# A change to a kernel

A Trainium2 kernel in raw Bass. Each change is traced through the code before it is run; then its result is given, and at the end why.

## The inputs

From the reference program:

~~~python
kernel_name = 'mk_adaln_d1_jaxref_r4_33bfbf'
_drawn_inputs = setup_inputs
def setup_inputs(seed: int=0):
    np.random.seed(seed)
    _w = jnp.asarray
    def _L0_attn_setup():
        import jax, jax.numpy as jnp
        import numpy as np
        EPS = 1.1920929e-07
        def _rms(x):
            return x * jax.lax.rsqrt(jnp.mean(x * x, axis=-1, keepdims=True) + EPS)
        key = jax.random.key(seed)
        k0, k1, k2, k3 = jax.random.split(key, 4)
        B, S, D, DFF = (4, 512, 512, 2048)
        x = jax.random.normal(k0, (B, S, D), dtype=jnp.float32)
        w_qkv = jax.random.normal(k1, (3 * D, D), dtype=jnp.float32) * 0.02
        w_swiglu = jax.random.normal(k2, (2 * DFF, D), dtype=jnp.float32) * 0.02
        w_out = jax.random.normal(k3, (D, DFF), dtype=jnp.float32) * 0.02
        return {'x': x, 'w_qkv': w_qkv, 'w_swiglu': w_swiglu, 'w_out': w_out}
    _L0_attn_in = _L0_attn_setup()
    def _L0_ffn_setup():
        import jax, jax.numpy as jnp
        import numpy as np
        K = 2
        def gelu(v):
            return jax.nn.gelu(v, approximate=False)
        key = jax.random.key(seed)
        ks = jax.random.split(key, 10)
        B, S, D, H, E = (4, 512, 512, 256, 8)
        SH = 2 * H
        u = lambda k_, shape, b: jax.random.uniform(k_, shape, jnp.float32, -b, b)
        return {'x': jax.random.normal(ks[0], (B, S, D), jnp.float32), 'gate_w': u(ks[1], (D, E), 1.0 / D), 'w1': u(ks[2], (E, D, H), 1.0 / D), 'b1': u(ks[3], (E, H), 1.0 / np.sqrt(D)), 'w2': u(ks[4], (E, H, D), 1.0 / H), 'b2': u(ks[5], (E, D), 1.0 / np.sqrt(H)), 'shared_w1': u(ks[6], (D, SH), 1.0 / D), 'shared_b1': u(ks[7], (SH,), 1.0 / np.sqrt(D)), 'shared_w2': u(ks[8], (SH, D), 1.0 / SH), 'shared_b2': u(ks[9], (D,), 1.0 / np.sqrt(SH))}
    _L0_ffn_in = _L0_ffn_setup()
    _L0_c = _w((lambda *s: np.random.randn(*s).astype(np.float32) * 0.05)(2, 512))
    _L0_wmod = _w((lambda *s: np.random.randn(*s).astype(np.float32) * 0.05)(512, 6 * 512) * 512 ** (-0.5))
    _d = {'L0_attn_x': _L0_attn_in['x'], 'L0_attn_w_qkv': _L0_attn_in['w_qkv'], 'L0_attn_w_swiglu': _L0_attn_in['w_swiglu'], 'L0_attn_w_out': _L0_attn_in['w_out'], 'L0_ffn_gate_w': _L0_ffn_in['gate_w'], 'L0_ffn_w1': _L0_ffn_in['w1'], 'L0_ffn_b1': _L0_ffn_in['b1'], 'L0_ffn_w2': _L0_ffn_in['w2'], 'L0_ffn_b2': _L0_ffn_in['b2'], 'L0_ffn_shared_w1': _L0_ffn_in['shared_w1'], 'L0_ffn_shared_b1': _L0_ffn_in['shared_b1'], 'L0_ffn_shared_w2': _L0_ffn_in['shared_w2'], 'L0_ffn_shared_b2': _L0_ffn_in['shared_b2'], 'L0_c': _L0_c, 'L0_wmod': _L0_wmod}
    _x0 = _d['L0_attn_x']
    _d['L0_attn_x'] = jax.random.normal(jax.random.fold_in(jax.random.key(seed), 1), (2, 2048, 512), dtype=_x0.dtype)
    del _x0
    return _d
def setup_inputs(seed=0):
    import zlib
    import numpy as np
    out = dict(_drawn_inputs(seed))
    spreads = {}
    factors = {'L0_attn_w_qkv': 8.0,
     'L0_attn_w_swiglu': 8.0,
     'L0_attn_w_out': 8.0,
     'L0_ffn_gate_w': 170.887,
     'L0_ffn_w1': 200.0,
     'L0_ffn_b1': 200.0,
     'L0_ffn_w2': 187.852,
     'L0_ffn_b2': 200.0,
     'L0_ffn_shared_w1': 200.0,
     'L0_ffn_shared_b1': 200.0,
     'L0_ffn_shared_w2': 200.0,
     'L0_ffn_shared_b2': 200.0}
    for name, (base, spread) in spreads.items():
        noise = np.random.default_rng([zlib.crc32(name.encode()), seed]).standard_normal(out[name].shape)
        drawn = base * np.exp(spread * noise) if base else spread * noise
        out[name] = jnp.asarray(drawn.astype(out[name].dtype))
    for name, factor in factors.items():
        out[name] = (out[name] * factor).astype(out[name].dtype)
    return out
~~~

## The kernel

This version passes the check below. Parts that the changes do not touch are left out, as marked.

~~~python
from collections import namedtuple
from contextlib import ExitStack
import math
import concourse.bass as bass
from concourse import mybir
F32 = mybir.dt.float32
F32R = mybir.dt.float32r
I32 = mybir.dt.int32
U32 = mybir.dt.uint32
ALU = mybir.AluOpType
ACT = mybir.ActivationFunctionType
AX_X = mybir.AxisListType.X
P = 128
# ... lines 14 to 22 left out
KB = 1024
# ... lines 24 to 27 left out
def build(nc, x_tok, c, wmod, w_qkv, w_swi, w_sh, w_exp, b1s, b1r, b2p, b2s, gate_w, ident, tri, rank, tokid, ebase,
          thr, jota, steps, dues, jcol_in, list0, zrows, out):
    N, D = x_tok.shape
    NT = N // TT
    NC = D // P
    NB_SEQ = c.shape[1] // NC
    T_SEQ = NT // NB_SEQ
    E = gate_w.shape[1] // NC
# ... lines 36 to 47 left out
    NSLOT = (2 * N + E * (P - 1)) // P
# ... lines 49 to 67 left out
    with ctx:
        def at(name, kb, shape, dt=F32):
            return nc.alloc_sbuf_tensor_at(name, shape, dt, offset=BASE + int(kb * KB))
        def sem(name):
            return ctx.enter_context(nc.semaphore(name))
        def sems(suffix, names):
            return namedtuple("Sems", names)(*[sem(f"{n}_{suffix}") for n in names.split()])
# ... lines 75 to 92 left out
        tab_f = at("tab_f", 24, [P, 4, NSLOT])
# ... lines 94 to 126 left out
        rows_t = [at(f"rows_t{i}", k, [P, D]) for i, k in enumerate((156, 158, 160, 162, 176, 178, 136, 138))]
        NR_0 = 4
        NR = len(rows_t)
        o_t = [at(f"o_t{i}", k, [P, D]) for i, k in enumerate((164, 166, 168, 170, 180, 182, 128, 130, 132, 134))]
        NO = len(o_t)
        gb_row = at("gb_row", 174, [P, D])
        gT_hi = at("gT_hi", 184, [P, 2, H], F32R)
        gT_lo = at("gT_lo", 186, [P, 2, H], F32R)
        p_t = [at(f"p_t{i}", 188 + 2 * i, [P, D]) for i in range(2)]
        u_t = at("u_t", 200, [P, 2, H])
        gl_t = at("gl_t", 202, [P, 2, H])
        small = [204 * KB]
        def sm(name, shape, dt=F32):
            n = 4
            for s in shape[1:]:
                n *= s
            t = nc.alloc_sbuf_tensor_at(name, shape, dt, offset=BASE + small[0])
            small[0] += (n + 31) // 32 * 32
            assert small[0] <= SIZE
            return t
        lblk = at("lblk", 204, [NSLOT, P, 2])
# ... lines 148 to 154 stand in the diff
        tab_at = small[0]
        tab = nc.alloc_sbuf_tensor_at("tab", [P, 2, NSLOT], I32, offset=BASE + tab_at)
        c_t = sm("c_t", [P, NC * NB_SEQ])
        c_e = sm("c_e", [P, NC * NB_SEQ])
        stat_a = sm("stat_a", [P, 2, NSUB, 6])
        mv_a = sm("mv_a", [P, 2, NSUB, 2])
        rs_a = sm("rs_a", [P, 2, NSUB])
        ss_a = sm("ss_a", [P, 2, NSUB])
        r_pair = sm("r_pair", [P, 2, NSUB, 2])
        r2_a = sm("r2_a", [P, 2, NSUB])
        ms_a = sm("ms_a", [P, 2, 2])
        sd_a = sm("sd_a", [P, 2, 2])
        rk_a = sm("rk_a", [P, 2, 2])
        u_a = sm("u_a", [P, 2])
        a_a = sm("a_a", [P, 2])
        y0_a = sm("y0_a", [P, 2])
        b_a = sm("b_a", [P, 2])
        eps_t = sm("eps_t", [P, 3])
        eps_ln, eps_rms, seed_shift = eps_t[:, 0:1], eps_t[:, 1:2], eps_t[:, 2:3]
        gw_t = sm("gw_t", [P, NC * E])
        rank_t = sm("rank_t", [P, E])
        tokid_t = sm("tokid_t", [P, NT * NSUB])
        assert small[0] >= tab_at + 2 * NSLOT * 4
        ebase_t = sm("ebase_t", [P, E])
        b1s_t = sm("b1s_t", [P, NB_S])
        stat = sm("stat", [P, NSUB, 6])
        mv = sm("mv", [P, NSUB, 2])
        var_t = sm("var_t", [P, NSUB])
        half_t = sm("half_t", [P, NSUB], I32)
        rstd = sm("rstd", [P, NSUB])
        sqv = sm("sqv", [P, NSUB])
        prev = sm("prev", [P, NSUB, E])
        lg, eq, top1, lg2, top2, mask, slot_f = [
            at(n, 198 + i / 8, [P, NSUB, E]) for i, n in enumerate(("lg", "eq", "top1", "lg2", "top2", "mask", "slot_f"))]
# ... lines 189 to 195 stand in the diff
        lg_rows = at("lg_rows", 196, [E, TT])
        nt_e = sm("nt_e", [P, E])
        cum_e = sm("cum_e", [P, E])
        bank = [ctx.enter_context(nc.psum_tensor(f"bank{i}", [P, TT], F32)) for i in range(8)]
        b_qk, b_x = bank[6], bank[7]
        const_in, c_in, turn_in = sem("const_in"), sem("c_in"), sem("turn_in")
        wmod_in = [sem(f"wmod_in{v}") for v in range(3)]
        raw_in = [sem(f"raw_in{i}") for i in range(4)]
        raw_sw = [sem("raw_sw0"), sem("raw_sw1")]
        w_hi_ok, w_ok = sem("w_hi_ok"), sem("w_ok")
        set_ok = sem("set_ok")
        c_exp, c_silu = sem("c_exp"), sem("c_silu")
        mod_mm, mod_row, gain_ok, shift_ok = [sem(n) for n in ("mod_mm", "mod_row", "gain_ok", "shift_ok")]
        mod_st = sem("mod_st")
        xa_in, x_in, r_in = sem("xa_in"), sem("x_in"), sem("r_in")
        r_st, x1_st, out_st = sem("r_st"), sem("x1_st"), sem("out_st")
        xh_ok, xl_ok = sem("xh_ok"), sem("xl_ok")
        y_st, hT_st, pad_st = sem("y_st"), sem("hT_st"), sem("pad_st")
        hr_st = sem("hr_st")
        a = sems("first", "h_ok sq_ok r_ok tr_ok hi_ok lo_ok mm ms_ok seed_ok rk_ok we_ok kv_ok cum den_ok sum_ok rec_ok y_ok")
        act_chain, pool_chain, dve_chain = sem("act_chain"), sem("pool_chain"), sem("dve_chain")
        ffn = {p: sems(p, "up act_ok s_ok sh_ok sl_ok dn ev_ok") for p in "bcs"}
        bc_in, r0_ok = sem("bc_in"), sem("r0_ok")
        n2 = sems("norm_2", "h_ok x1_ok tr_ok hT_ok logit_mm rows_ok lt_mm d_ok th_ok mask_ok rk_mm pos_ok gt_ok gt_tr gr_ok "
                         "cnt_mm tab_ok")
        lst_st = sem("lst_st")
        b_in, tb_in, gs_in = sem("b_in"), sem("tb_in"), sem("gs_in")
        b2_ok, g_st = sem("b2_ok"), sem("g_st")
# ... lines 224 to 229 stand in the diff
        rt = sems("routed", "tr_ok xh_ok xl_ok up u1_ok u_ok gl_ok gt_ok gh_ok gl_lo dn og_ok gr_ok o_ok")
        PASS = {"b": 0, "c": 1, "s": 2}
        def ch(t, m):
            return t[:, m * TT:(m + 1) * TT]
        def rows(t):
            return t[:, :].rearrange("p (c n) -> p c n", c=NC)
        def tokens(dram, t):
            return dram[t * TT:(t + 1) * TT, :].rearrange("(g p) d -> p g d", p=P)
        def piece_of(i):
            if i < B0:
                return w_qkv[i], w_blk[:, 1 + i, 0, :], w_blk[:, 1 + i, 1, :], SWI_W
            if i < S0:
                j = i - B0
                p = place(j % NB)
                return w_swi[j], w_blk[:, p, 0, :], w_blk[:, p, 1, :], SWI_W
            if i < R0:
                j = i - S0
                return w_sh[j], w_shr[:, j, 0, :], w_shr[:, j, 1, :], MOE_W
            e, part = (i - R0) // 2, (i - R0) % 2
            n = H if part == 0 else D
            at_ = E_PLACE[e] * KB // 4 + part * 2 * MOE_W
# ... lines 251 to 253 left out
        def norm_bank(u):
            return b_x if u < LAST else bank[6]
        block = ctx.enter_context(nc.Block())
        @block.sync
        def _(sp):
# ... lines 259 to 282 left out
            for dst, src in ((ident_t, ident), (tri_t, tri)):
# ... lines 284 to 323 left out
            def load_bcast(dst, v, q):
                sp.dma_start(dst[:, :], mod_dram[v, q:q + 1, :].broadcast_to([P, D])).then_inc(bc_in, 16)
# ... lines 326 to 368 left out
            def load_gain(q):
                sp.dma_start(gbs_t[q][:, :], mod_dram[V_GB, q:q + 1, :].broadcast_to([P, D])).then_inc(gs_in, 16)
# ... lines 371 to 381 left out
            for q in range(NB_SEQ):
                if q == 0:
                    sp.wait_ge(y_st, 16 * NG)
                    for dst, src in ((thr_t, thr), (jota_t, jota)):
                        sp.dma_start(dst[:, :], src).then_inc(tb_in, 16)
                    sp.dma_start(steps_t[:, :, :], steps.rearrange("p (k e) -> p k e", k=2)).then_inc(tb_in, 16)
                for t in range(T_SEQ * q, T_SEQ * (q + 1)):
                    if t >= 1:
                        second_norm_out(t - 1)
                    if t == T_SEQ * q:
                        load_bcast(cb1, V_CB, q)
                        load_bcast(sbb, V_SB, q)
                        load_bcast(gb_t, V_GB, q)
                        sp.dma_start(gbb[:, :], b2s.broadcast_to([P, D])).then_inc(bc_in, 16)
                    if t >= 2:
                        gates_out(t - 2)
                    if t >= 1:
                        hT_out(t - 1)
                    nxt = ("c", t + 2) if t + 2 < NT else ("s", t + 2 - NT)
                    next_x(*nxt)
            sp.wait_ge(ffn["c"].s_ok, NB * NT)
            load_gain(0)
            sp.wait_ge(ffn["c"].ev_ok, NSUB * NT)
            sp.dma_start(b2_raw[:, :], b2p).then_inc(b_in, 16)
            gates_in(0)
            second_norm_out(LAST)
            sp.dma_start(jcol[:, :], jcol_in).then_inc(tb_in, 16)
            for t in range(NT):
                if t == 1:
# ... lines 411 to 421 stand in the diff
                    next_x("s", t + 2)
                if t == LAST:
                    sp.wait_ge(xl_ok, NC * NT * 3)
                    sp.dma_start(b1r_t[:, :], b1r).then_inc(b_in, 16)
                sp.wait_ge(ffn["s"].ev_ok, NSUB * (t + 1))
                sp.dma_start(tokens(out, t), r_t[:, :, :]).then_inc(out_st, 16)
# ... lines 428 to 433 stand in the diff
                        due = sp.value_load(due_t[0:1, d - 1, j:j + 1], min_val=16, max_val=16 * NSLOT)
                        sp.wait_ge(sc_st[(j - d) % NA], due)
                        sp.sem_inc(settled)
                if j >= NA:
                    sp.wait_ge(sc_st[j % NA], 16 * (j // NA))
                sp.sem_inc(sc_go)
            for s, n in ((y_st, 16 * NG), (pad_st, 32), (mod_st, 16 * (2 * NB_SEQ + 4)), (hT_st, 16 * NT), (x1_st, 16 * NT), (r_st, 16 * NT), (g_st, 16 * NT),
                         (out_st, 16 * NT)):
                sp.wait_ge(s, n)
            for k in range(NA):
                sp.wait_ge(sc_st[k], 16 * ((NSLOT + NA - 1 - k) // NA))
        @block.gpsimd
        def _(pool):
            def split_piece(i):
                _, hi, lo, n = piece_of(i)
                if i < SP_PIECES:
                    pool.wait_ge(raw_in[i % 2], 16 * (i // 2))
                else:
                    pool.wait_ge(raw_sw[i % 2], 16 * ((i - SP_PIECES) // 2 + 1))
                src = raw[i % 2][:, 0:n] if i < S0 else raw_4[i % 2][:, :]
                if i >= R0:
# ... lines 455 to 515 left out
            def scatter(j):
# ... lines 517 to 521 left out
                pool.indirect_dma_start(
                    out, bass.IndirectOffsetOnAxis(ap=ids_t[:, j:j + 1], axis=0), o_t[j % NO][:, :], None,
                    compute_op=ALU.add).then_inc(sc_st[j % NA], 16)
            pool.wait_ge(n2.tab_ok, 1)
            pool.wait_ge(lst_st, 16 * 2 * NSUB * NT)
            pool.indirect_dma_start(
                lblk[:, :, :].rearrange("p r w -> p (r w)"), None, list_dram.rearrange("(b r) w -> b (r w)", r=P),
# ... lines 529 to 555 left out
        def _(pe):
# ... lines 557 to 577 left out
            def turn_group(g):
# ... lines 579 to 583 left out
                for m in range(NC):
                    ins = nc.tensor.transpose(bank_h[:, m * P:(m + 1) * P], xr[:, g % (2 * NSUB), m * P:(m + 1) * P],
                                              ident_t[:, :])
# ... lines 587 to 606 left out
            def sums(g):
# ... lines 608 to 614 left out
                for m in range(NC):
                    at_ = slice(m * P, (m + 1) * P)
                    ins = nc.tensor.transpose(bank_e[:, at_], e_t[g % 2][:, at_], ident_t[:, :])
# ... lines 618 to 649 left out
            def up2(p, t, s):
# ... lines 651 to 654 left out
                first = NC * (NT * PASS[p] + t) if s == 0 else None
                for half in range(2):
# ... lines 657 to 660 left out
                    from_x(bank[4 + o % 3][:, :], w, half * QKV_W, first if half == 0 else None).then_inc(f.up, 1)
# ... lines 662 to 668 left out
            def down(p, t, s, w, col, nb):
# ... lines 670 to 672 left out
                for g in range(NSUB):
# ... lines 674 to 681 left out
                    last = s == nb - 1
                    ins = by_tokens(bank[g][:, :], s_hi[:, k, g * P:(g + 1) * P], s_lo[:, k, g * P:(g + 1) * P],
                                    w, col, s == 0, last and p != "s")
                    if last and p == "s":
# ... lines 686 to 691 left out
            def rows_to_hT(u, g):
# ... lines 693 to 695 left out
                for m in range(NC):
                    ins = nc.tensor.transpose(norm_bank(u)[:, m * P:(m + 1) * P], hrow[:, g, m * P:(m + 1) * P], ident_t[:, :])
# ... lines 698 to 704 left out
            def logits_to_tokens(u):
                pe.wait_ge(n2.rows_ok, u + 1)
                for s in range(NSUB):
                    ins = nc.tensor.transpose(norm_bank(u)[:, s * E:(s + 1) * E], lg_rows[:, s * P:(s + 1) * P],
                                              ident_t[0:E, 0:E])
# ... lines 710 to 715 left out
            def gates_to_rows(u):
                pe.wait_ge(n2.gt_ok, u + 1)
                for s in range(NSUB):
                    ins = nc.tensor.transpose(norm_bank(u)[0:64, s * P:(s + 1) * P], gtok[:, s, :], ident_t[:, :])
# ... lines 720 to 749 left out
            def slot_rows(j):
# ... lines 751 to 753 left out
                for m in range(NC):
                    ins = nc.tensor.transpose(bank_x[j % 2][:, m * P:(m + 1) * P], rows_t[j % NR][:, m * P:(m + 1) * P],
                                              ident_t[:, :])
# ... lines 757 to 770 left out
            def slot_turn(j):
# ... lines 772 to 776 left out
                for m in range(HC):
                    ins = nc.tensor.transpose(bank_g[j % 2][:, m * P:(m + 1) * P], gl_t[:, j % 2, m * P:(m + 1) * P],
                                              ident_t[:, :])
# ... lines 780 to 797 left out
            def shared_tile(t):
                for s in range(NB_S + 2):
# ... lines 800 to 807 left out
                    if (t, s) == (0, 1):
                        logits_to_tokens(LAST - 1)
                    if (t, s) == (1, 3):
                        ranks_of(LAST - 1)
                    if (t, s) == (2, 2):
                        gates_to_rows(LAST - 1)
                    if (t, s) in ((0, 4), (0, 5), (1, 0), (1, 1)):
                        rows_to_hT(LAST, (4, 5, 0, 1).index(s))
                    if (t, s) == (1, 4):
                        logits(LAST)
                    if (t, s) == (2, 0):
                        logits_to_tokens(LAST)
                    if (t, s) == (2, 5):
                        ranks_of(LAST)
                    if (t, s) == (3, 4):
                        gates_to_rows(LAST)
                        pe.wait_ge(n2.gr_ok, LAST)
                        nc.tensor.matmul(b_x[:, 0:E], mean_w[:, :], prev[:, 0, :], start=True,
                                         stop=True).then_inc(n2.cnt_mm, 1)
                    if (t, s) == (5, 3):
                        pe.wait_ge(lb_in, 16)
# ... lines 829 to 834 stand in the diff
                    pe.wait_ge(n2.tab_ok, 1)
                    at_e = [expert(j) for j in range(3)]
                shared_tile(t)
            slot_up(0, at_e[0])
            slot_rows(2)
            slot_up(1, at_e[1])
            slot_turn(0)
            for j in range(NSLOT):
                if j + 3 < NSLOT:
                    slot_rows(j + 3)
                if j + 2 < NSLOT:
                    slot_up(j + 2, at_e[j + 2])
                if j + 1 < NSLOT:
                    slot_turn(j + 1)
                slot_down(j, at_e[j])
                if j + 3 < NSLOT:
                    at_e.append(expert(j + 3))
        @block.scalar
        def _(act):
            act.wait_ge(c_in, 16)
            nc.scalar.preload_act_table_set(EXP_LN_SET)
            nc.scalar.activation(c_e[:, :], c_t[:, :], ACT.Exp, scale=-1.0).then_inc(c_exp, 1)
            n_chain = [0]
            def then(ins):
                n_chain[0] += 1
                ins.then_inc(act_chain, 1)
                act.wait_ge(act_chain, n_chain[0])
# ... lines 862 to 1080 left out
        def _(dve):
# ... lines 1082 to 1086 left out
            def then(ins):
                n_chain[0] += 1
                ins.then_inc(dve_chain, 1)
                dve.wait_ge(dve_chain, n_chain[0])
            dve.wait_ge(c_exp, 1)
            then(nc.vector.tensor_scalar(c_e[:, :], c_e[:, :], 1.0, None, ALU.add))
# ... lines 1093 to 1095 left out
            nc.vector.tensor_copy(c_b[:, :, :], c_t[:, :].rearrange("p (k o) -> p k o", o=1).broadcast_to(
                [P, NC * NB_SEQ, P])).then_inc(c_silu, 1)
            def rsqrt(dst, var, half, tmp_):
                then(nc.vector.tensor_scalar(half, var.bitcast(I32), 1, None, ALU.logical_shift_right))
                then(nc.vector.tensor_scalar(dst.bitcast(I32), half, -1.0, float(RSQRT_MAGIC), ALU.mult, ALU.add))
                for _ in range(3):
# ... lines 1102 to 1104 left out
                    then(nc.vector.scalar_tensor_tensor(out=dst, in0=tmp_, scalar=1.5, in1=dst, op0=ALU.add,
# ... lines 1106 to 1115 left out
            def take_gain(q):
                dve.wait_ge(mod_mm, 1 + 2 * q)
                nc.vector.tensor_scalar(gain_a[q][:, :], bank[2 * q][:, :], 1.0, None, ALU.add).then_inc(gain_ok, 1)
# ... lines 1119 to 1121 left out
            def deviations(t):
# ... lines 1123 to 1125 left out
                then(nc.vector.tensor_scalar(var_t[:, :], mv_a[:, t % 2, :, 1], LN_EPS, None, ALU.add))
                rsqrt(rs_a[:, t % 2, :], var_t[:, :], half_t[:, :], sqv[:, :])
            def norm(g):
# ... lines 1129 to 1135 left out
                nc.vector.scalar_tensor_tensor(out=row, in0=row, scalar=rs_a[:, t % 2, n:n + 1], in1=shift_a[q][:, :],
                                               op0=ALU.mult, op1=ALU.add).then_inc(a.h_ok, 1)
            def roots(t):
                dve.wait_ge(a.sq_ok, NSUB * (t + 1))
                pair = r_pair[:, t % 2, :, :]
                then(nc.vector.tensor_scalar(var_t[:, :], ss_a[:, t % 2, :], 1.0 / D, RMS_EPS, ALU.mult, ALU.add))
# ... lines 1142 to 1150 left out
            def scales(g):
# ... lines 1152 to 1154 left out
                then(nc.vector.tensor_scalar(u_a[:, :], ms_a[:, g % 2, :], r2_a[:, t % 2, n:n + 1], RMS_EPS, ALU.mult,
                                             ALU.add))
# ... lines 1157 to 1162 left out
                nc.vector.scalar_tensor_tensor(out=rk_a[:, g % 2, :], in0=b_a[:, :], scalar=1.5, in1=y0_a[:, :],
                                               op0=ALU.add, op1=ALU.mult).then_inc(a.rk_ok, 1)
# ... lines 1165 to 1175 left out
            def denominator(g):
                dve.wait_ge(a.cum, 3 * g + 1)
                dve.wait_ge(a.den_ok, g)
                if g % G_SEQ == 0:
                    then(nc.vector.tensor_scalar(W_t[g % 2][:, :], bank[0][:, :], W_EPS, None, ALU.add))
                else:
                    sum_before = in_chunks(W_t[(g - 1) % 2])[:, :, P - 1:P].broadcast_to([P, NC, P])
                    then(nc.vector.tensor_tensor(in_chunks(W_t[g % 2]), in_chunks(bank[0]), sum_before, ALU.add))
                dve.wait_ge(a.cum, 3 * g + 2)
                nc.vector.scalar_tensor_tensor(out=den_t[g % 2][:, :], in0=bank[1][:, :], scalar=1.0, in1=W_t[g % 2][:, :],
                                               op0=ALU.add, op1=ALU.mult).then_inc(a.den_ok, 1)
# ... lines 1187 to 1251 left out
            def token_stats():
# ... lines 1253 to 1258 left out
                then(nc.vector.tensor_scalar(var_t[:, :], mv[:, :, 1], LN_EPS, None, ALU.add))
                then(nc.vector.tensor_scalar(half_t[:, :], var_t[:, :].bitcast(I32), 1, None, ALU.logical_shift_right))
                then(nc.vector.tensor_scalar(rstd[:, :].bitcast(I32), half_t[:, :], -1.0, float(RSQRT_MAGIC),
                                             ALU.mult, ALU.add))
                for _ in range(3):
# ... lines 1264 to 1266 left out
                    then(nc.vector.scalar_tensor_tensor(out=rstd[:, :], in0=sqv[:, :], scalar=1.5, in1=rstd[:, :],
                                                        op0=ALU.add, op1=ALU.mult))
            def fix_gain(t, sign):
                then(nc.vector.tensor_scalar(sign[:, :], t[:, :], 0.0, 2.0, ALU.is_ge, ALU.mult))
# ... lines 1271 to 1281 left out
            def rows_for_c(q):
                dve.wait_ge(bc_in, 16 * (10 + 4 * q))
                fix_gain(gb_t, tmp[0])
                then(nc.vector.tensor_scalar(cb1[:, :], cb1[:, :], 1.0, None, ALU.add))
                then(nc.vector.tensor_tensor(gbb[:, :], gbb[:, :], gb_t[:, :], ALU.mult))
            def first_residual(t, g):
# ... lines 1288 to 1291 left out
                then(nc.vector.tensor_tensor(r_t[:, g, :], r_t[:, g, :], b1_t[:, :], ALU.add))
                nc.vector.tensor_tensor(r_t[:, g, :], r_t[:, g, :], z[:, :], ALU.add).then_inc(r0_ok, 1)
            def gain_and_add(f, t, gain):
                before = n_chain[0]
                for g in range(NSUB + 1):
# ... lines 1297 to 1302 left out
                    if g >= 1:
                        dve.wait_ge(dve_chain, before + g)
                        nc.vector.tensor_tensor(r_t[:, g - 1, :], r_t[:, g - 1, :], tmp[(g - 1) % 2][:, :],
                                                ALU.add).then_inc(f.ev_ok, 1)
# ... lines 1307 to 1313 left out
            def second_norm(u, g):
# ... lines 1315 to 1320 left out
                nc.vector.tensor_tensor(h, h, sbb[:, :], ALU.add).then_inc(n2.h_ok, 1)
                nc.vector.tensor_tensor(r_t[:, g, :], r_t[:, g, :], gbb[:, :], ALU.add).then_inc(n2.x1_ok, 1)
            def wide(t):
                return t[:, :].rearrange("p (s o) -> p s o", o=1).broadcast_to([P, NSUB, E])
            ranks = rank_t[:, :].rearrange("p (o e) -> p o e", o=1).broadcast_to([P, NSUB, E])
            bases = ebase_t[:, :].rearrange("p (o e) -> p o e", o=1).broadcast_to([P, NSUB, E])
            def first_max(onehot, src, top):
                then(nc.vector.reduce_max(top[:, :], src[:, :, :], axis=AX_X))
                then(nc.vector.tensor_tensor(eq[:, :, :], src[:, :, :], wide(top), ALU.is_equal))
                then(nc.vector.tensor_tensor(eq[:, :, :], eq[:, :, :], ranks, ALU.mult))
                then(nc.vector.reduce_max(fst[:, :], eq[:, :, :], axis=AX_X))
                then(nc.vector.tensor_tensor(onehot[:, :, :], eq[:, :, :], wide(fst), ALU.is_equal))
            def gating(u):
# ... lines 1334 to 1337 left out
                then(nc.vector.scalar_tensor_tensor(out=lg2[:, :, :], in0=top1[:, :, :], scalar=-3.0e38,
                                                    in1=lg[:, :, :], op0=ALU.mult, op1=ALU.add))
                first_max(top2, lg2, m2)
                nc.vector.tensor_tensor(m1[:, :], m1[:, :], m2[:, :], ALU.subtract).then_inc(n2.d_ok, 1)
                if u > 0:
                    then(nc.vector.tensor_tensor(prev[:, 0, :], prev[:, 3, :], mask[:, 3, :], ALU.add))
                then(nc.vector.tensor_tensor(mask[:, :, :], top1[:, :, :], top2[:, :, :], ALU.add))
                for s in range(1, NSUB):
                    ins = nc.vector.tensor_tensor(prev[:, s, :], prev[:, s - 1, :], mask[:, s - 1, :], ALU.add)
# ... lines 1347 to 1349 left out
            def positions(u):
                dve.wait_ge(n2.rk_mm, u + 1)
                then(nc.vector.tensor_tensor(slot_f[:, :, :],
                                             norm_bank(u)[:, 0:NSUB * E].rearrange("p (s e) -> p s e", s=NSUB),
                                             bases, ALU.add))
# ... lines 1355 to 1359 left out
                for k, onehot in enumerate((top1, top2)):
# ... lines 1361 to 1363 left out
                    then(nc.vector.tensor_scalar(pay[:, :, k, 1], th[:, :], 0.5 if k == 0 else -0.5, 0.5, ALU.mult,
                                                 ALU.add))
                nc.vector.tensor_copy(pos[:, :], at_.rearrange("p s k -> p (s k)")).then_inc(n2.pos_ok, 1)
            def gates(u):
                if u > 0:
                    dve.wait_ge(n2.gt_tr, u)
                for k, onehot in enumerate((top1, top2)):
                    gate = pay[:, :, k, 1:2].broadcast_to([P, NSUB, E])
                    then(nc.vector.tensor_tensor(onehot[:, :, :], onehot[:, :, :], gate, ALU.mult))
                then(nc.vector.tensor_tensor(top1[:, :, :], top1[:, :, :], top2[:, :, :], ALU.add))
                then(nc.vector.tensor_copy(gtok[:, :, 0:E].bitcast(F32R), top1[:, :, :]))
                nc.vector.tensor_copy(gtok[:, :, 32:32 + E], gtok[:, :, 0:E])
                nc.vector.tensor_tensor(gtok[:, :, E:2 * E], top1[:, :, :], gtok[:, :, 0:E],
                                        ALU.subtract).then_inc(n2.gt_ok, 1)
            def hooks_c(t, s):
                if t == 0 and s == 0:
                    nc.vector.memset(gtok[:, :, :], 0.0)
                if t >= 2 and s == 0:
                    gating(t - 2)
                if t >= 2 and s == 2:
                    positions(t - 2)
                    gates(t - 2)
                if t >= 1 and s == 0:
                    token_stats()
                if t == 1 and s == 0:
                    rows_for_c(0)
                if t - 1 == T_SEQ and s == 0:
                    rows_for_c(1)
                if t >= 1 and 1 <= s <= NSUB:
                    second_norm(t - 1, s - 1)
# ... lines 1394 to 1400 stand in the diff
                then(nc.vector.reduce_sum(nt_e[:, :], tab_c[:, :, :], axis=AX_X))
                then(nc.vector.tensor_scalar(nt_e[:, :], nt_e[:, :], 1.0, None, ALU.max))
                then(nc.vector.tensor_tensor_scan(cum_e[:, :], nt_e[:, :], nt_e[:, :], 0.0, ALU.add, ALU.bypass))
                ends = cum_e[:, :].rearrange("p (o e) -> p o e", o=1).broadcast_to([P, NSLOT, E])
                sizes = nt_e[:, :].rearrange("p (o e) -> p o e", o=1).broadcast_to([P, NSLOT, E])
                then(nc.vector.tensor_tensor(tab_g[:, :, :], tokens_row, ends, ALU.is_ge))
                then(nc.vector.reduce_sum(tab_f[:, 0, :], tab_g[:, :, :], axis=AX_X))
# ... lines 1408 to 1421 stand in the diff
                    then(nc.vector.tensor_tensor(tab_h[:, :, :], tab_g[:, :, :], sizes, ALU.mult))
                    then(nc.vector.reduce_sum(tab_f[:, 2 + k, :], tab_h[:, :, :], axis=AX_X))
                    then(nc.vector.tensor_scalar(tab_f[:, 2 + k, :], tab_f[:, 2 + k, :], float(first), None, ALU.add))
                then(nc.vector.tensor_copy(tab[:, :, :], tab_f[:, 2:4, :]))
                over = eq[:, 0, :]
                then(nc.vector.tensor_scalar(over, cum_e[:, :], jcol[:, 0:1], None, ALU.is_le))
                then(nc.vector.reduce_sum(m1[:, 0:1], over, axis=AX_X))
                then(nc.vector.tensor_tensor(over, over, nt_e[:, :], ALU.mult))
                then(nc.vector.reduce_sum(m2[:, 0:1], over, axis=AX_X))
                then(nc.vector.scalar_tensor_tensor(out=m1[:, 0:1], in0=m1[:, 0:1], scalar=float(REGION // P),
                                                    in1=jcol[:, 0:1], op0=ALU.mult, op1=ALU.add))
                then(nc.vector.tensor_tensor(m1[:, 0:1], m1[:, 0:1], m2[:, 0:1], ALU.subtract))
                nc.vector.tensor_copy(blk_t[:, :], m1[:, 0:1]).then_inc(n2.tab_ok, 1)
            def lists():
                dve.wait_ge(lb_tr, 1)
# ... lines 1437 to 1442 stand in the diff
                nc.vector.tensor_tensor(b2_t[32:GK, :], b2_raw[32:GK, :], b2_t[32:GK, :].bitcast(F32),
                                        ALU.subtract).then_inc(b2_ok, 1)
            for p in "bc":
                for t in range(NT):
                    for s in range(NB):
                        block_bc(p, t, s)
                        if p == "b":
                            if t == 0 and s == 0:
                                denominator(NG - 1)
                            if t == 0 and s == 2:
                                quotient(NG - 1)
                                rows_for_b(0)
                            if t == T_SEQ and s == 2:
                                rows_for_b(1)
                            if s == 2:
                                dve.wait_ge(r_in, 16 * (t + 1))
                                token_stats()
                            if 3 <= s < 3 + NSUB:
                                first_residual(t, s - 3)
                            if t == 0 and s == 7:
                                nc.vector.memset(prev[:, :, :], 0.0)
# ... lines 1464 to 1486 left out
                dve.wait_ge(f.dn, NB_S * (t + 1))
                dve.wait_ge(r_in, 16 * (2 * NT + t + 1))
                gain_and_add(f, t, gbs_t[t // T_SEQ])
            for t in range(NT):
                for s in range(NB_S):
                    block_s(t, s)
                    if (t, s) == (0, 0):
                        dve.wait_ge(ffn["c"].ev_ok, NSUB * NT)
                        token_stats()
                    if t == 0:
                        second_norm(LAST, s)
                    if (t, s) == (0, 1):
                        second_bias()
                    if (t, s) == (1, 0):
                        gating(LAST - 1)
                    if (t, s) == (2, 0):
                        positions(LAST - 1)
                        gates(LAST - 1)
                    if (t, s) == (2, 2):
                        gating(LAST)
                    if (t, s) == (3, 1):
# ... lines 1508 to 1517 stand in the diff
                if t + 1 < NT:
                    split(NC * (NT * PASS["s"] + t + 1))
                evacuate_s(t)
            def slot_u(j, e):
                dve.wait_ge(rt.up, j + 1)
                if j >= 2:
                    dve.wait_ge(rt.gl_ok, j - 1)
                u = u_t[:, j % 2, :]
                nc.vector.tensor_tensor(u, bank_u[j % 2][:, 0:H], b1r_t[:, bass.ds(e, H)],
                                        ALU.add).then_inc(rt.u1_ok, 1)
                dve.wait_ge(rt.u1_ok, j + 1)
                nc.vector.tensor_tensor(u, u, bank_u[j % 2][:, H:2 * H], ALU.add).then_inc(rt.u_ok, 1)
            def slot_g(j):
                dve.wait_ge(rt.gh_ok, j + 1)
                nc.vector.tensor_tensor(gT_lo[:, j % 2, :], bank_g[j % 2][:, 0:H], gT_hi[:, j % 2, :].bitcast(F32),
                                        ALU.subtract).then_inc(rt.gl_lo, 1)
            def expert(j):
                return dve.value_load(tab[0:1, 1, j:j + 1], min_val=0, max_val=(E - 1) * H)
            def slot_o(j):
                if j >= 1:
                    dve.wait_ge(rt.o_ok, j)
                nc.vector.scalar_tensor_tensor(out=gb_row[:, :], in0=gbd_t[:, :], scalar=late_t[:, j:j + 1],
                                               in1=gbs_t[0][:, :], op0=ALU.mult, op1=ALU.add).then_inc(rt.gr_ok, 1)
# ... lines 1541 to 1545 left out
                if j >= NO:
                    dve.wait_ge(sc_st[(j - NO) % NA], 16 * ((j - NO) // NA + 1))
# ... lines 1548 to 1566 left out
def kernel(**inputs):
    import concourse.bacc as bacc
    import numpy as np
    from concourse.bass_utils import run_bass_kernel_spmd
    x = np.ascontiguousarray(inputs["L0_attn_x"])
    B, S, D = x.shape
    nc_, n = D // P, B * S
    E, _, H = inputs["L0_ffn_w1"].shape
    def blocks(w, rows_, cols):
        return np.asarray(w).reshape(rows_ // P, P, cols // P, P).transpose(2, 0, 1, 3)
    def wide(v):
        return np.tile(np.asarray(v).reshape(1, -1), (P, 1))
    w_qkv = np.asarray(inputs["L0_attn_w_qkv"]).T
    w_qkv = np.concatenate([w_qkv[:, D:2 * D], w_qkv[:, 0:D], w_qkv[:, 2 * D:]], axis=1).reshape(nc_, P, 3 * D)
    swi = np.asarray(inputs["L0_attn_w_swiglu"])
    F = swi.shape[0] // 2
    up = blocks(swi.T, D, 2 * F).transpose(0, 2, 1, 3).reshape(2, F // P, P, D)
    down = np.asarray(inputs["L0_attn_w_out"]).T.reshape(F // P, P, D)
    w_swi = np.concatenate([up[1], up[0], down], axis=2)
    sh = blocks(inputs["L0_ffn_shared_w1"], D, D).transpose(0, 2, 1, 3).reshape(nc_, P, D)
    w_sh = np.concatenate([sh, np.asarray(inputs["L0_ffn_shared_w2"]).reshape(nc_, P, D)], axis=2)
    w1 = np.asarray(inputs["L0_ffn_w1"]).reshape(E, nc_, P, H).transpose(0, 2, 1, 3).reshape(E, P, nc_ * H)
    w2 = np.asarray(inputs["L0_ffn_w2"]).reshape(E, H // P, P, D).transpose(0, 2, 1, 3).reshape(E, P, H // P * D)
    c = np.asarray(inputs["L0_c"]).reshape(B, nc_, P).transpose(2, 1, 0).reshape(P, nc_ * B)
    wmod = np.asarray(inputs["L0_wmod"]).reshape(nc_, P, 6, D).transpose(2, 1, 0, 3).reshape(6, P, nc_ * D)
    gate_w = np.asarray(inputs["L0_ffn_gate_w"]).reshape(nc_, P, E).transpose(1, 0, 2).reshape(P, nc_ * E)
    b2 = np.asarray(inputs["L0_ffn_b2"])
    b2p = np.concatenate([b2, b2, np.zeros((32 - 2 * E, D), np.float32), b2])
    first = [32 * KB // 4 + e * 4096 for e in range(4)] + [0, 4096] + [96 * KB // 4, 112 * KB // 4]
    steps = np.zeros((2, E), np.float32)
    steps[0, :E - 1] = np.diff(first)
    steps[1, :E - 1] = H
    slots = (2 * n + E * (P - 1)) // P
    list_rows = E * n + slots * P
    list0 = np.zeros((list_rows, 2), np.float32)
    list0[:, 0] = n + np.arange(list_rows) % P
    spare = slots - 2 * n // P
    list0[E * n:, 0] += P * (1 + np.arange(slots) % spare).repeat(P)
    arrays = {
        "x_tok": x.reshape(n, D),
        "c": c, "wmod": wmod, "w_qkv": w_qkv, "w_swi": w_swi, "w_sh": w_sh, "w_exp": np.stack([w1, w2], axis=1),
        "b1s": np.asarray(inputs["L0_ffn_shared_b1"]).reshape(-1, P).T,
        "b1r": wide(inputs["L0_ffn_b1"]), "b2p": b2p,
        "b2s": np.asarray(inputs["L0_ffn_shared_b2"]).reshape(1, D), "gate_w": gate_w,
        "ident": np.eye(P, dtype=np.float32),
        "tri": np.triu(np.ones((P, P), np.float32)),
        "rank": wide(np.arange(E, 0, -1, dtype=np.float32)),
        "tokid": np.arange(n, dtype=np.float32).reshape(-1, P).T,
        "ebase": wide(np.arange(E, dtype=np.float32) * n - 1),
# ... lines 1616 to 1622 stand in the diff
    }
    arrays = {k: np.ascontiguousarray(v) for k, v in arrays.items()}
    nc = bacc.Bacc("TRN2", target_bir_lowering=False, num_devices=1)
    args = [nc.dram_tensor(k, v.shape, mybir.dt.from_np(v.dtype), kind="ExternalInput").ap()
            for k, v in arrays.items()]
    out = nc.dram_tensor("out", (n + P * (1 + spare), D), F32, kind="ExternalOutput").ap()
    build(nc, *args, out)
    r = run_bass_kernel_spmd(nc, [arrays], core_ids=[0])
    return np.asarray(r.results[0]["out"])[:n].reshape(B, S, D)
~~~

## The check

Each version is built for the chip and then run in the instruction-level simulator with its race detector on. The run must end, and the outputs must be finite and agree with the reference within bounds. A version can fail by a data race, a semaphore race, a deadlock, NaN or inf, wrong values, a read of memory that it has not written, or a refusal by the build. The simulator fills memory that was never written with NaN and refuses most reads of bytes that still belong to an earlier tile.

## Change 1, to the kernel above

~~~diff
--- before.py
+++ after.py
@@ -148,7 +148,7 @@
         ids_t = at("ids_t", 198, [P, NSLOT], U32)
         gate_t = at("gate_t", 198 + 9 / 32, [P, NSLOT])
         late_t = at("late_t", 198 + 18 / 32, [P, NSLOT])
-        due_t = at("due_t", 198.875, [P, 3, NSLOT], I32)
+        due_t = at("due_t", 198.875, [1, 3, NSLOT], I32)
         mean_w = sm("mean_w", [P, P])
         tri_t = sm("tri_t", [P, P])
         ident_t = sm("ident_t", [P, P])
@@ -189,7 +189,8 @@
         m1, m2, fst, th = [sm(n, [P, NSUB]) for n in ("m1", "m2", "fst", "th")]
         pos_f = sm("pos_f", [P, NT * NSUB, 2])
         pos = sm("pos", [P, NSUB * 2], U32)
-        dues_t = at("dues_t", 27, [P, 3, NSLOT])
+        meet_t = at("meet_t", 199.71875, [1, NSLOT])
+        meet_t2 = sm("meet_t2", [1, NSLOT])
         jcol = sm("jcol", [P, 1])
         blk_t = sm("blk_t", [P, 1], U32)
         pay = sm("pay", [P, NSUB, 2, 2])
@@ -224,6 +225,7 @@
         gi_in, gin_ok = sem("gi_in"), sem("gin_ok")
         lb_in, lb_tr, lb_ok = sem("lb_in"), sem("lb_tr"), sem("lb_ok")
         rw_in = [sem(f"rw_in{i}") for i in range(NR)]
+        due_ok = sem("due_ok")
         NA = 4
         sc_st = [sem(f"sc_st{i}") for i in range(NA)]
         settled, sc_go = sem("settled"), sem("sc_go")
@@ -411,11 +413,11 @@
                     hT_out(LAST)
                 if t == 5:
                     gates_out(LAST)
+                    sp.dma_start(due_t[:, :, :], dues.rearrange("p (k j) -> p k j", k=3)).then_inc(tb_in, 16)
                 if t == 3:
                     gates_out(LAST - 1)
                     sp.wait_ge(b2_ok, 1)
                     load_gain(1)
-                    sp.dma_start(dues_t[:, :, :], dues.rearrange("p (k j) -> p k j", k=3)).then_inc(tb_in, 16)
                 if t + 1 < NT:
                     gates_in(t + 1)
                 if t + 2 < NT:
@@ -428,6 +430,7 @@
                 sp.wait_ge(out_st, 16 * (t + 1))
                 if t < LAST:
                     load_r(x1_dram, t + 1)
+            sp.wait_ge(due_ok, 1)
             for j in range(1, NSLOT):
                 for d in range(1, NA):
                     if j >= d:
@@ -829,6 +832,9 @@
                         for k in range(2):
                             ins = nc.tensor.transpose(b_x[:, k * P:k * P + NSLOT], lblk[:, :, k],
                                                       ident_t[0:NSLOT, 0:NSLOT])
+                        for k in range(2):
+                            ins = nc.tensor.transpose(b_x[0:1, (2 + k) * P:(2 + k) * P + NSLOT],
+                                                      lblk[:, k * (P - 1), 0:1], ident_t[0:NSLOT, 0:NSLOT])
                         ins.then_inc(lb_tr, 1)
             for t in range(NT):
                 if t == LAST:
@@ -1394,7 +1400,7 @@
             tokens_row = jota_t[:, :].rearrange("p (j o) -> p j o", o=1).broadcast_to([P, NSLOT, E])
             def slots_of_experts():
                 dve.wait_ge(n2.cnt_mm, 1)
-                dve.wait_ge(tb_in, 16 * 5)
+                dve.wait_ge(tb_in, 16 * 4)
                 counts = b_x[:, 0:E].rearrange("p (e o) -> p e o", o=1).broadcast_to([P, E, N // P])
                 starts = thr_t[:, :].rearrange("p (o k) -> p o k", o=1).broadcast_to([P, E, N // P])
                 then(nc.vector.tensor_tensor(tab_c[:, :, :], counts, starts, ALU.is_gt))
@@ -1408,14 +1414,6 @@
                 then(nc.vector.tensor_tensor(tab_h[:, :, :], tab_g[:, :, :], sizes, ALU.mult))
                 then(nc.vector.reduce_sum(tab_f[:, 1, :], tab_h[:, :, :], axis=AX_X))
                 then(nc.vector.tensor_tensor(tab_f[:, 1, :], jota_t[:, :], tab_f[:, 1, :], ALU.subtract))
-            def order_of_additions():
-                then(nc.vector.tensor_scalar(tab_f[:, 2, :], tab_f[:, 1, :], 0.0, None, ALU.is_equal))
-                then(nc.vector.tensor_scalar(tab_f[:, 3, :], tab_f[:, 0, :], float(E), None, ALU.is_ge))
-                then(nc.vector.tensor_tensor(tab_f[:, 2, :], tab_f[:, 2, :], tab_f[:, 3, :], ALU.is_gt))
-                fresh = tab_f[:, 2:3, :].broadcast_to([P, 3, NSLOT])
-                then(nc.vector.scalar_tensor_tensor(out=dues_t[:, :, :], in0=fresh, scalar=16.0, in1=dues_t[:, :, :],
-                                                    op0=ALU.mult, op1=ALU.add))
-                then(nc.vector.tensor_scalar(due_t[:, :, :], dues_t[:, :, :], 16.0, None, ALU.max))
             def places():
                 for k, first in enumerate((E_PLACE[0] * KB // 4, 0)):
                     sizes = steps_t[:, k, :].rearrange("p (o e) -> p o e", o=1).broadcast_to([P, NSLOT, E])
@@ -1437,6 +1435,19 @@
                 nc.vector.tensor_copy(gate_t[:, :], b_x[:, P:P + NSLOT])
                 nc.vector.tensor_scalar(late_t[:, :], b_x[:, 0:NSLOT], float(T_SEQ * TT), None, ALU.is_ge)
                 nc.vector.tensor_copy(ids_t[:, :], b_x[:, 0:NSLOT]).then_inc(lb_ok, 1)
+            def order_of_additions():
+                dve.wait_ge(tb_in, 16 * 5)
+                first, last = [b_x[0:1, (2 + k) * P:(2 + k) * P + NSLOT] for k in range(2)]
+                for d in range(1, NA):
+                    due, meet, meet_2 = due_t[:, d - 1, d:], meet_t[:, d:], meet_t2[:, d:]
+                    then(nc.vector.tensor_copy(meet, first[:, d:]))
+                    then(nc.vector.tensor_tensor(meet, meet, last[:, 0:NSLOT - d], ALU.is_le))
+                    then(nc.vector.tensor_copy(meet_2, first[:, 0:NSLOT - d]))
+                    then(nc.vector.tensor_tensor(meet_2, meet_2, last[:, d:], ALU.is_le))
+                    then(nc.vector.tensor_tensor(meet, meet, meet_2, ALU.mult))
+                    then(nc.vector.scalar_tensor_tensor(out=due, in0=meet, scalar=16.0, in1=due, op0=ALU.mult,
+                                                        op1=ALU.add))
+                nc.vector.tensor_scalar(due_t[:, :, :], due_t[:, :, :], 16, None, ALU.max).then_inc(due_ok, 1)
             def second_bias():
                 dve.wait_ge(b_in, 16)
                 then(nc.vector.tensor_copy(b2_t[:, :], b2_raw[:, :]))
@@ -1508,10 +1519,12 @@
                         positions(LAST)
                         then(nc.vector.tensor_tensor(prev[:, 0, :], prev[:, 3, :], mask[:, 3, :], ALU.add))
                         gates(LAST)
-                    if t == 4 and s < 3:
-                        (slots_of_experts, order_of_additions, places)[s]()
+                    if t == 4 and s < 2:
+                        (slots_of_experts, places)[s]()
                     if (t, s) == (6, 0):
                         lists()
+                    if (t, s) == (6, 1):
+                        order_of_additions()
                 if t == LAST:
                     slot_x(0)
                     slot_x(1)
@@ -1616,7 +1629,7 @@
         "thr": wide(np.arange(n // P, dtype=np.float32) * P),
         "jota": wide(np.arange(slots, dtype=np.float32)),
         "steps": wide(steps),
-        "dues": wide(np.stack([16 * ((np.arange(slots) - d).clip(0) // 4) for d in (1, 2, 3)]).astype(np.float32)),
+        "dues": np.stack([16 * ((np.arange(slots) - d).clip(0) // 4) for d in (1, 2, 3)]).reshape(1, -1).astype(np.int32),
         "jcol_in": np.arange(P, dtype=np.float32).reshape(P, 1),
         "list0": list0,
         "zrows": np.zeros((P * (1 + spare), D), np.float32),
~~~

### Trace

1. Hunks in order.
 - `due_t` goes from [P,3,NSLOT] to [1,3,NSLOT] I32 at 198.875 KiB.
 - `dues_t` goes; `meet_t` [1,NSLOT] comes at 199.71875 KiB and `meet_t2` comes through `sm`.
 - Semaphore `due_ok` is added.
 - SP loads `dues` straight into `due_t` at t == 5 (before: t == 3), still adding 16 to `tb_in`.
 - SP waits `due_ok` before the slot loop.
 - PE adds two one-row transposes into `b_x` columns from 256 and 384, before `lb_tr`.
 - `slots_of_experts` waits 64 on `tb_in`, not 80.
 - `order_of_additions` is rewritten, reads `b_x`, and moves from (4,1) to (6,1); `places` moves to (4,1).
 - The host array `dues` becomes int32 [1, 213].

2. Shapes: N = 4096, D = 512, E = 8, P = 128, so NSLOT = (8192 + 1016) // 128 = 71. NT = 8, LAST = 7, NSUB = 4.

3. Do the placed tiles overlap? `due_t` starts at byte 203648 and takes 852, ending at 204500. `meet_t` starts at 204512 and takes 284, ending at 204796. `u_t` starts at 204800. `late_t` ends at 198.5625 KiB + 284 B, below 198.875. The seven tiles of 128 B from `lg` to `slot_f` end exactly at 198.875. They are clear of each other; hidden tiles in that gap cannot be judged.

4. Does `sm` still fit? From 204 KiB: three square tables 1536; `c_t` to `tokid_t` 1024 (2560); `ebase_t`, `b1s_t` 64; `stat` 96, `mv` 32, four small ones 128, `prev` 128 (3008); `m1` to `th` 128, `pos_f` 256, `pos` 32 (3424); `meet_t2` 288 (3712); `jcol`, `blk_t`, `pay` 128; `nt_e`, `cum_e` 64: 3904 bytes. That is 192 short of 208 KiB, the usable size the Trainium skill's SBUF page gives. SIZE itself is not printed, but 3904 stays under 4096.

5. Can `tb_in` be met by the wrong DMAs? The order is `thr`, `jota`, `steps`, `jcol`, then `dues`: five, 80. The wait for 64 is in DVE tile 4. SP issues the fifth at its t == 5, after `sp.wait_ge(ffn["s"].ev_ok, NSUB * (t + 1))` with t = 4, so after DVE evacuates tile 4, which follows the hook at (4,0). Hence only the first four can meet 64. The DMA page's warning about two DMAs sharing one semaphore does not bite. The wait for 80 has all five behind it.

6. Is there a cycle? SP needs tile 4 evacuated to issue `dues`; DVE needs it at (6,1). `gates_out(LAST)` needs work that DVE finished at tile 3. SP waits `due_ok` only after its tile loop, and DVE reaches (6,1) without any slot work. No cycle appears.

7. Are the PE operands legal? `lblk[:, k * (P - 1), 0:1]` is [71,1]; the identity is [71,71]; the output is [1,71]. Columns 256..326 and 384..454 lie inside bank 7, beside 0..70 and 128..198. They are fp32 transposes, and clearing written-bits leaves data in place, by the PSUM page. `lb_tr` rides on the fourth transpose, and matmuls complete in program order, so one increment covers all four.

8. Does anything overwrite `b_x` before (6,1) reads it? Before, gathering rows followed `lb_ok`, which came after every read of `b_x`. The new reads follow `lb_ok`, so that chain no longer covers them. PE tiles use banks 0 to 3 (`down`) and 4 to 5 (`up1`). The first `slot_rows` calls are in left-out lines; the printed ones begin with `slot_rows(2)` after tile 7. DVE's `split` for tile 7 is issued after the s loop of tile 6, and each PSUM read at (6,1) is completed by `then`. PE work behind tile 7's `up` therefore follows the reads. Exactly where slots 0 and 1 are issued is not shown; the routed work visible on DVE also starts at `t == LAST`.

9. DVE operands. Every tensor op has at most one PSUM input: `is_le` takes `meet` from SBUF and `last` from PSUM. Slices have equal length, 71 - d: 70, 69, 68. `scalar_tensor_tensor` mixes fp32 `meet` with int32 `due`; the Vector page says integer operands are converted, exact below 2^24. Values reach at most 16*17 + 16 = 288. `first`, copied into `meet` for `first[:, d:]`, is written before use, and `meet_2` likewise. Each step is chained by `then`.

10. The last op passes the int 16 to `max` on int32. Would it be a raw pattern? The scalar-operands page says an immediate is fp32 outside bit-vector mode, and `max` is arithmetic. So 0 becomes 16, matching `min_val=16`.

11. Is the new ordering sufficient? For j and d, `due` is 16*((j-d)//4), plus 16 if the id ranges meet. For j = 1, d = 1: 0 or 16, raised to 16, so slot 0 is done. For j = 40, d = 3: 16*9 = 144, or 160, which is completion of scatter 37, number 10 on its semaphore. For j = 70, d = 1: 16*17 = 272 or 288; slot 69 is number 18 on `sc_st[1]`. Distance 4 is closed by `16 * (j // NA)`, and longer distances by earlier turns. No due exceeds the completion of an earlier scatter, so no hang.

12. Do first and last bound a block? Positions come from running counts, so real ids ascend within an expert. Pads are n + r % 128 and exceed real ids, so a partial block ends at 4096 + 127 and meets every other partial block. Spare blocks start at 4096 + 128*(1 + i mod 7), disjoint at distances 1 to 3. Rows shared by two scatters imply meeting ranges. Concurrent scatters with disjoint rows already occur among blocks of one expert.

13. Readers of removed state: `tab_f` rows 2 and 3 are written afresh in `places`; no printed reader of `dues_t` remains. SP's `value_load` on `due_t` now follows `due_ok`, which sits on the last write.

14. The riskiest new access is the read of `b_x` at (6,1), after `lb_ok`. It is closed on the printed lines by `split(NC * (NT * PASS["s"] + t + 1))`, which comes after it and which tile 7 needs. The remaining doubt is the unseen first `slot_rows` calls. The forecast is a pass.

Verdict before the run: it passes the check (chance of passing: 80 in 100).

### Result

The version passed the check. It also gave the right result on a Trainium2 chip.

## Why change 1 passed

A near version failed with a data race:

~~~text
RaceCondition: Single-core race (core 0)
READ(dues_t_204) without proper synchronization with prior op WRITE(w_all_51) which is Pool instruction #163, but this READ is only synchronized with Pool instructions through #148.
Prior Instruction I-3584 :  PL TensorTensor wait:S[w_hi_ok]>=36 out=[dt.float32r@w_all_51_set+6656:[[32768, 128], [1024, 2], [1, 512]]] in=[dt.float32@raw_4_1_86_set:[[1024, 128], [1, 1024]], dt.float32@w_all_51_set+6144:[[32768, 128], [1024, 2], [1, 512]]] op=AluOpType.subtract  update:S[w_ok]++1
[cut]
~~~

From that version to this one (the hunks that bear on the fault; 2 others are left out):

~~~diff
--- before.py
+++ after.py
@@ -149,5 +149,5 @@
         gate_t = at("gate_t", 198 + 9 / 32, [P, NSLOT])
         late_t = at("late_t", 198 + 18 / 32, [P, NSLOT])
-        due_t = at("due_t", 198.875, [P, 3, NSLOT], I32)
+        due_t = at("due_t", 198.875, [1, 3, NSLOT], I32)
         mean_w = sm("mean_w", [P, P])
         tri_t = sm("tri_t", [P, P])
@@ -190,7 +190,6 @@
         pos_f = sm("pos_f", [P, NT * NSUB, 2])
         pos = sm("pos", [P, NSUB * 2], U32)
-        ends_t = at("ends_t", 190, [1, 2, NSLOT])
-        meet_t = at("meet_t", 190.75, [1, 2, NSLOT])
-        dues_t = at("dues_t", 27, [P, 3, NSLOT])
+        meet_t = at("meet_t", 199.71875, [1, NSLOT])
+        meet_t2 = sm("meet_t2", [1, NSLOT])
         jcol = sm("jcol", [P, 1])
         blk_t = sm("blk_t", [P, 1], U32)
@@ -415,9 +414,9 @@
                 if t == 5:
                     gates_out(LAST)
+                    sp.dma_start(due_t[:, :, :], dues.rearrange("p (k j) -> p k j", k=3)).then_inc(tb_in, 16)
                 if t == 3:
                     gates_out(LAST - 1)
                     sp.wait_ge(b2_ok, 1)
                     load_gain(1)
-                    sp.dma_start(dues_t[:, :, :], dues.rearrange("p (k j) -> p k j", k=3)).then_inc(tb_in, 16)
                 if t + 1 < NT:
                     gates_in(t + 1)
@@ -1438,15 +1437,16 @@
                 nc.vector.tensor_copy(ids_t[:, :], b_x[:, 0:NSLOT]).then_inc(lb_ok, 1)
             def order_of_additions():
-                ends = b_x[0:1, 2 * P:4 * P].rearrange("p (k j) -> p k j", k=2)[:, :, 0:NSLOT]
-                then(nc.vector.tensor_copy(ends_t[:, :, :], ends))
-                first, last = ends_t[:, 0, :], ends_t[:, 1, :]
+                dve.wait_ge(tb_in, 16 * 5)
+                first, last = [b_x[0:1, (2 + k) * P:(2 + k) * P + NSLOT] for k in range(2)]
                 for d in range(1, NA):
-                    due, meet = dues_t[0:1, d - 1, d:], meet_t[:, 0, d:]
-                    then(nc.vector.tensor_tensor(meet, first[:, d:], last[:, 0:NSLOT - d], ALU.is_le))
-                    then(nc.vector.tensor_tensor(meet_t[:, 1, d:], first[:, 0:NSLOT - d], last[:, d:], ALU.is_le))
-                    then(nc.vector.tensor_tensor(meet, meet, meet_t[:, 1, d:], ALU.mult))
+                    due, meet, meet_2 = due_t[:, d - 1, d:], meet_t[:, d:], meet_t2[:, d:]
+                    then(nc.vector.tensor_copy(meet, first[:, d:]))
+                    then(nc.vector.tensor_tensor(meet, meet, last[:, 0:NSLOT - d], ALU.is_le))
+                    then(nc.vector.tensor_copy(meet_2, first[:, 0:NSLOT - d]))
+                    then(nc.vector.tensor_tensor(meet_2, meet_2, last[:, d:], ALU.is_le))
+                    then(nc.vector.tensor_tensor(meet, meet, meet_2, ALU.mult))
                     then(nc.vector.scalar_tensor_tensor(out=due, in0=meet, scalar=16.0, in1=due, op0=ALU.mult,
                                                         op1=ALU.add))
-                nc.vector.tensor_scalar(due_t[0:1, :, :], dues_t[0:1, :, :], 16.0, None, ALU.max).then_inc(due_ok, 1)
+                nc.vector.tensor_scalar(due_t[:, :, :], due_t[:, :, :], 16, None, ALU.max).then_inc(due_ok, 1)
             def second_bias():
                 dve.wait_ge(b_in, 16)
~~~

The easiest place to break was the late read of the due table. `order_of_additions` now runs at `(6, 1)`, not in tile 4, so its input must live until then.

The near version kept that input in `dues_t = at("dues_t", 27, [P, 3, NSLOT])`. Its run names the pair: a READ of `dues_t_204` against a Pool subtract writing `w_all_51_set+6656`, `[1024, 2], [1, 512]`. Counted from the set's start, that write covers 26 to 28 and 30 to 32 KiB; `dues_t` takes 852 bytes from 27 KiB. The read was ordered with Pool only through #148, and the write is #163.

Here `dues` is loaded into `due_t` at 198.875 KiB and updated in place, and `dues_t` is gone. `due_t` ends at byte 204500, `meet_t` runs from 204512 to 204796, and `u_t` starts at 204800. `dve.wait_ge(tb_in, 16 * 5)` orders the load before the reads, and `due_ok` orders the last write before SP's `value_load`.

In the starting kernel the read came at tile 4, likely ahead of the Pool write; the lines pacing Pool are left out. The rule, from the message and the check, is that accesses to the same bytes, at least one of them a write, need an order.

The trace in hindsight. One phrase proves false: step 3 calls the tiles it lists clear of each other, but `late_t`, from 198.5625 KiB, shares bytes with `top2`, `mask` and `slot_f`. That sharing is in the starting kernel too and does not touch `due_t` or `meet_t`. Steps 3, 5 and 13 carry the pass: the bytes of `due_t` and `meet_t` are clear of each other and of `u_t`, the fifth load on `tb_in` precedes the reads, and `due_ok` precedes SP's use. The trace never asks why `dues_t` left 27 KiB, so the lifetime against expert weights, which the near version broke, is closed only because that tile is gone. Step 14 ranks the `b_x` read as the riskiest instead. Steps 3, 6 and 8 rest partly on left-out lines: hidden tiles, `gates_out`, and the first `slot_rows` calls. The clean run shows no race there in the simulator, and the right result on the chip agrees for that run.

To carry over. When a computation on hand-placed SBUF tiles moves later in a kernel, check for each tile it reads whether another engine reuses those bytes in the added interval, and whether a wait orders that reuse.
